# A change to a kernel

A Trainium2 kernel in Tile for eight cores. Each change is traced through the code before it is run; then its result is given, and at the end why.

## The inputs

From the reference program:

~~~python
kernel_name = 'mk_seq_postln_d1_jaxref_r4_3b8f8a'
~~~

The reference program's inputs, by name, type and shape, before any split over the cores:

~~~text
L0_attn_hidden_states: bfloat16 [8, 512, 512]
L0_attn_in_proj_w: bfloat16 [2048, 512]
L0_attn_conv_w: bfloat16 [1024, 4]
L0_attn_conv_b: bfloat16 [1024]
L0_attn_x_proj_w: bfloat16 [64, 1024]
L0_attn_dt_proj_w: bfloat16 [1024, 32]
L0_attn_dt_proj_b: bfloat16 [1024]
L0_attn_A_log: bfloat16 [1024, 16]
L0_attn_D: bfloat16 [1024]
L0_attn_out_proj_w: bfloat16 [512, 1024]
L0_ffn_gate_w: bfloat16 [8, 512]
L0_ffn_expert_w: bfloat16 [8, 512, 512]
L0_ffn_expert_b: bfloat16 [8, 512]
~~~

## The kernel

This version passes the check below.

~~~python
from concourse import mybir
import concourse.bass as bass
F32 = mybir.dt.float32
BF = mybir.dt.bfloat16
FH = mybir.dt.float16
AF = mybir.ActivationFunctionType
ALU = mybir.AluOpType
AX = ("core_a", "core_b", "hbm")
T = 128
NCH = 4
M = 8
NS = 16
NG = NCH * M * 4
def input_shard_spec():
    return {
        "L0_attn_hidden_states": (AX, None, None),
        "L0_ffn_expert_w": (AX, None, None),
        "L0_attn_out_proj_w": (None, AX),
    }
def kernel(tc, ins, outs):
    nc = tc.nc
    PS = bass.MemoryType.PSUM
    g = {k.split("_", 2)[2] if k.startswith("L0_attn") or k.startswith("L0_ffn") else k: v for k, v in ins.items()}
    hid, w_in, conv_w, conv_b = g["hidden_states"], g["in_proj_w"], g["conv_w"], g["conv_b"]
    w_x, w_dt, b_dt, A_log, D_, w_o = g["x_proj_w"], g["dt_proj_w"], g["dt_proj_b"], g["A_log"], g["D"], g["out_proj_w"]
    gate_w, ew, eb = g["gate_w"], g["expert_w"], g["expert_b"]
    out = outs[0]
    groups = [list(range(8))]
    from contextlib import ExitStack
    with ExitStack() as st:
        pool = lambda name, bufs, **k: st.enter_context(tc.tile_pool(name=name, bufs=bufs, **k))
        cst = pool("cst", 1)
        stg = pool("stg", 2)
        wk = pool("wk", 2)
        wk1 = pool("wk1", 1)
        wk3 = pool("wk3", 3)
        dr = pool("dr", 2, space=bass.MemoryType.DRAM)
        pA = pool("pA", 2, space=PS)
        pB = pool("pB", 2, space=PS)
        pY = pool("pY", 1, space=PS)
        pM = pool("pM", 3, space=PS)
        st.enter_context(tc.manual_schedule(engines=None))
        x_sb = cst.tile([128, NCH, 512], BF, name="x_sb")
        ident = cst.tile([128, 128], BF, name="ident")
        identh = cst.tile([128, 128], FH, name="identh")
        ones = cst.tile([128, T], BF, name="ones")
        cw16 = cst.tile([128, M, 5], BF, name="cw16")
        cw = cst.tile([128, M, 5], F32, name="cw")
        smallw = wk3.tile([128, 2048], BF, name="h")
        xpn = smallw[:, 0:1024]
        dtn = smallw[:, 1024:2048].rearrange("p (m k) -> p m k", m=M)
        al = cst.tile([128, M, NS], BF, name="al")
        A32 = cst.tile([128, M, NS], F32, name="A32")
        D16 = cst.tile([128, M], BF, name="D16")
        gwn = wk.tile([128, 512], BF, name="te")
        ebp = cst.tile([128, 512], BF, name="ebp")
        bias1 = cst.tile([128, 1], F32, name="bias1")
        g16 = cst.tile([128, 128], BF, name="g16")
        wT = cst.tile([128, 4, 2048], BF, name="wT")
        wall = cst.tile([128, 8, 5, 512], BF, name="wall")
        Dw = cst.tile([128, M, 5, 128], BF, name="Dw")
        DA = cst.tile([128, M, NS, 128], BF, name="DA")
        DD = cst.tile([128, M, 128], BF, name="DD")
        xpT = cst.tile([128, M, 128], BF, name="xpT")
        dtT = cst.tile([128, 1024], BF, name="dtT")
        gwT = cst.tile([128, 4, 128], BF, name="gwT")
        hl = cst.tile([128, M, NS], BF, name="hl")
        NDA = 4
        dAb = [cst.tile([128, 4, T], F32, name=f"dA{i}") for i in range(NDA)]
        py4 = pY.tile([128, 4, T], F32, name="py4")
        wxs = stg.tile([128, 8, 512], BF, name="stg")
        wzs = stg.tile([128, 8, 512], BF, name="stg")
        nc.sync.dma_start(out=x_sb[:, 0, :], in_=hid[0, 0:128, :])
        for i in range(2):
            nc.sync.dma_start(out=wxs[:, 4 * i:4 * i + 4, :], in_=w_in[512 * i:512 * i + 512, :].rearrange("(m p) k -> p m k", p=128))
        nc.scalar.dma_start(out=cw16[:, :, 0:4], in_=conv_w[:, :].rearrange("(m p) k -> p m k", p=128))
        nc.scalar.dma_start(out=cw16[:, :, 4:5], in_=conv_b[:].rearrange("(m p o) -> p m o", p=128, o=1))
        nc.scalar.dma_start(out=al[:], in_=A_log[:, :].rearrange("(m p) n -> p m n", p=128))
        nc.gpsimd.memset(ident[:], 1.0)
        nc.gpsimd.affine_select(out=ident[:], in_=ident[:], pattern=[[-1, 128]], compare_op=ALU.is_equal, fill=0.0, base=0, channel_multiplier=1)
        nc.gpsimd.memset(smallw[:], 0.0)
        nc.gpsimd.memset(bias1[:], 1.0)
        nc.gpsimd.affine_select(out=bias1[:], in_=bias1[:], pattern=[[0, 1]], compare_op=ALU.is_equal, fill=0.0, base=-32, channel_multiplier=1)
        nc.gpsimd.memset(gwn[:], 0.0)
        nc.gpsimd.memset(ones[:], 1.0)
        nc.gpsimd.tensor_copy(identh[:], ident[:])
        for i in range(NDA):
            nc.gpsimd.memset(dAb[i][:, :, 0:1], 0.0)
        nc.scalar.dma_start(out=xpn[0:32, :], in_=w_x[0:32, :])
        nc.scalar.dma_start(out=xpn[64:80, :], in_=w_x[48:64, :])
        nc.scalar.dma_start(out=xpn[96:112, :], in_=w_x[32:48, :])
        nc.scalar.dma_start(out=dtn[:, :, 0:32], in_=w_dt[:, :].rearrange("(m p) k -> p m k", p=128))
        nc.scalar.dma_start(out=dtn[:, :, 32:33], in_=b_dt[:].rearrange("(m p o) -> p m o", p=128, o=1))
        nc.sync.dma_start(out=D16[:], in_=D_[:].rearrange("(m p) -> p m", p=128))
        for i in range(2):
            nc.sync.dma_start(out=wzs[:, 4 * i:4 * i + 4, :], in_=w_in[1024 + 512 * i:1536 + 512 * i, :].rearrange("(m p) k -> p m k", p=128))
        nc.sync.dma_start(out=x_sb[:, 1:4, :], in_=hid[0, 128:512, :].rearrange("(c p) k -> p c k", p=128))
        nc.sync.dma_start(out=gwn[0:8, :], in_=gate_w[:, :])
        alt = [0]
        def pmt(dt=F32, shape=(4, 128)):
            if wide[0]:
                alt[0] = (alt[0] + 1) % 7
                p, nm = [(pM, "pm"), (pA, "pa"), (pM, "pm"), (pB, "pb"), (pM, "pm"), (pA, "pa"), (pB, "pb")][alt[0]]
                return p.tile([128, *shape], dt, name=nm)
            return pM.tile([128, *shape], dt, name="pm")
        wide = [True]
        def acopy(d, s):
            nc.scalar.copy(d, s)
        def vcopy(d, s):
            nc.vector.tensor_copy(d, s)
        def transpose4(dst, srcs, ev, dt=BF):
            p = pmt(dt)
            for j, s in enumerate(srcs):
                nc.tensor.transpose(p[:, j, :], s, (ident if dt == BF else identh)[:])
            ev(dst, p[:])
        def load_exp_ln():
            nc.scalar.add_instruction(mybir.InstLoadActFuncSet(name=nc.get_next_instruction_name(), act_func_set_id=6, engine=mybir.EngineType.Activation))
        def prep_w(half, m, ev):
            src = wzs if half else wxs
            mm = half * 8 + m
            transpose4(wT[:, :, mm * 128:(mm + 1) * 128], [src[:, m, kt * 128:(kt + 1) * 128] for kt in range(4)], ev)
        def prep_Dw(hf):
            for m in range(hf * 4, hf * 4 + 4):
                for k in range(5):
                    nc.vector.tensor_scalar(out=Dw[:, m, k, :], in0=ident[:], scalar1=cw[:, m, k:k + 1], scalar2=None, op0=ALU.mult)
        def prep_xpT(hf, ev):
            transpose4(xpT[:, hf * 4:hf * 4 + 4, :], [xpn[:, (hf * 4 + j) * 128:(hf * 4 + j + 1) * 128] for j in range(4)], ev)
        def prep_dtT(hf, ev):
            transpose4(dtT[:, hf * 512:(hf + 1) * 512].rearrange("p (j d) -> p j d", j=4), [dtn[:, hf * 4 + j, :] for j in range(4)], ev)
        def prep_DA_v(m):
            for n in range(NS):
                nc.vector.tensor_scalar(out=DA[:, m, n, :], in0=ident[:], scalar1=A32[:, m, n:n + 1], scalar2=None, op0=ALU.mult)
        def prep_DA_p(m):
            nc.gpsimd.tensor_tensor(out=DA[:, m], in0=ident[:].unsqueeze(1).to_broadcast([128, NS, 128]),
                                    in1=A32[:, m].unsqueeze(2).to_broadcast([128, NS, 128]), op=ALU.mult)
        def prep_DD():
            nc.gpsimd.tensor_tensor(out=DD[:], in0=ident[:].unsqueeze(1).to_broadcast([128, M, 128]),
                                    in1=D16[:].unsqueeze(2).to_broadcast([128, M, 128]), op=ALU.mult)
        own = {}
        def own_load():
            own["n"] = stg.tile([128, 8, 512], BF, name="stg")
            nc.sync.dma_start(out=own["n"][:, 0:4, :], in_=ew[0].rearrange("(a p) k -> p a k", p=128))
            nc.sync.dma_start(out=own["n"][:, 4, :].rearrange("p (a k) -> p a k", a=4), in_=w_o[:, :].rearrange("(a p) k -> p a k", p=128))
            nc.sync.dma_start(out=ebp[0:8, :], in_=eb[:, :])
            own["t"] = stg.tile([128, 8, 512], BF, name="stg")
        def own_T(i):
            n, t = own["n"], own["t"]
            if i < 4:
                srcs = [n[:, a, i * 128:(i + 1) * 128] for a in range(4)]
            else:
                srcs = [n[:, 4, a * 128:(a + 1) * 128] for a in range(4)]
            transpose4(t[:, i, :].rearrange("p (a o) -> p a o", a=4), srcs, acopy)
        def own_send():
            with tc.collective(replica_groups=groups, shared_outs=[wall[:]], sems=1) as cc:
                (recv,) = cc.sems
                inc = cc.remote_dma_broadcast_einops(wall[:], own["t"][:, 0:5, :], remote_sem=recv, repeat="R p a f -> S p R a f")
                cc.wait_inc(recv, inc, acquire=[wall[:]])
        def prep_gate():
            transpose4(gwT[:], [gwn[:, kt * 128:(kt + 1) * 128] for kt in range(4)], acopy)
        S = [dict() for _ in range(NCH)]
        def pro_xT(c):
            s = S[c]
            s["xT"] = wk1.tile([128, 4, T], BF, name="xT")
            transpose4(s["xT"][:], [x_sb[:, c, kt * 128:(kt + 1) * 128] for kt in range(4)], acopy)
            s["xin"] = wk.tile([128, M, 3 + T], FH, name="xin")
            if c == 0:
                nc.gpsimd.memset(s["xin"][:, :, 0:3], 0.0)
            else:
                nc.gpsimd.tensor_copy(s["xin"][:, :, 0:3], S[c - 1]["xin"][:, :, T:T + 3])
        def mm_w(c, p, j, m):
            for kt in range(4):
                nc.tensor.matmul(p[:, j, :], wT[:, kt, m * 128:(m + 1) * 128], S[c]["xT"][:, kt, :], start=(kt == 0), stop=(kt == 3))
        def pro_in(c, i, ev=acopy):
            s = S[c]
            if i % 2 == 0:
                s["pin"] = pmt()
            p = s["pin"]
            for j in (2 * (i % 2), 2 * (i % 2) + 1):
                mm_w(c, p, j, (i // 2) * 4 + j)
            if i % 2:
                hf = i // 2
                ev(s["xin"][:, hf * 4:hf * 4 + 4, 3:3 + T], p[:])
        def pro_conv(c, i):
            s = S[c]
            if i % 2 == 0:
                s["pc", i // 2] = pmt()
            p = s["pc", i // 2]
            for j in (2 * (i % 2), 2 * (i % 2) + 1):
                m = (i // 2) * 4 + j
                for k in range(4):
                    nc.tensor.matmul(p[:, j, :], Dw[:, m, k, :], s["xin"][:, m, k:k + T], start=(k == 0), stop=False)
                nc.tensor.matmul(p[:, j, :], Dw[:, m, 4, :], ones[:], start=False, stop=True)
        def pro_z(c, i):
            s = S[c]
            if i % 2 == 0:
                s["pz", i // 2] = pmt()
            for j in (2 * (i % 2), 2 * (i % 2) + 1):
                mm_w(c, s["pz", i // 2], j, 8 + (i // 2) * 4 + j)
        def silu_x(c, hf):
            s = S[c]
            if hf == 0:
                s["xc"] = wk.tile([128, M, T], FH, name="xc")
            nc.scalar.activation(s["xc"][:, hf * 4:hf * 4 + 4, :], s["pc", hf][:], AF.Silu)
        def silu_z(c, hf):
            s = S[c]
            if hf == 0:
                s["sz"] = wk.tile([128, M, T], FH, name="sz")
            nc.scalar.activation(s["sz"][:, hf * 4:hf * 4 + 4, :], s["pz", hf][:], AF.Silu)
        def pro_silu(c):
            silu_x(c, 0)
            silu_x(c, 1)
            pro_z(c, 2)
            pro_z(c, 3)
            silu_z(c, 0)
            silu_z(c, 1)
            load_exp_ln()
        def pro_xp(c):
            s = S[c]
            xc = s["xc"]
            p = pmt(F32, (512,))
            for m in range(M):
                nc.tensor.matmul(p[:, 0:T], xpT[:, m, :], xc[:, m, :], start=(m == 0), stop=(m == M - 1))
            for m in range(M):
                nc.tensor.matmul(p[:, T:T + NS], xc[:, m, :], xpT[:, m, 96:112], start=(m == 0), stop=(m == M - 1))
            s["dtC"] = wk.tile([128, T], BF, name="dtC")
            nc.scalar.activation(s["dtC"][:], p[:, 0:T], AF.Identity, bias=bias1[:])
            s["BT"] = wk.tile([128, NS], F32, name="BT")
            nc.scalar.copy(s["BT"][:], p[:, T:T + NS])
            cd = dr.tile([NS, T], BF, name="cd")
            nc.sync.dma_start(out=cd[:], in_=s["dtC"][64:80, :])
            s["Cb"] = wk.tile([128, NS, T], BF, name="Cb")
            nc.sync.dma_start(out=s["Cb"][:], in_=cd[:].partition_broadcast(128))
        def pro_Bd(c, q):
            s = S[c]
            if q == 0:
                s["Bd"] = wk.tile([128, NS, T], BF, name="Bd")
            if c == 0:
                for n in range(4 * q, 4 * q + 4):
                    nc.vector.tensor_scalar(out=s["Bd"][:, n, :], in0=ident[:], scalar1=s["BT"][:, n:n + 1], scalar2=None, op0=ALU.mult)
            else:
                nc.gpsimd.tensor_tensor(out=s["Bd"][:, 4 * q:4 * q + 4, :], in0=ident[:].unsqueeze(1).to_broadcast([128, 4, 128]),
                                        in1=s["BT"][:, 4 * q:4 * q + 4].unsqueeze(2).to_broadcast([128, 4, 128]), op=ALU.mult)
        def pro_dt(c, hf):
            s = S[c]
            if hf == 0:
                s["dl"] = wk.tile([128, M, T], BF, name="dl")
            p = pmt()
            for j in range(4):
                m = hf * 4 + j
                nc.tensor.matmul(p[:, j, :], dtT[:, m * 128:(m + 1) * 128], s["dtC"][:], start=True, stop=True)
            a = wk.tile([128, 4, T], F32, name="spa")
            nc.scalar.activation(a[:], p[:], AF.Abs)
            nc.scalar.activation(a[:], a[:], AF.Exp, scale=-1.0)
            nc.scalar.activation(a[:], a[:], AF.Ln, bias=1.0)
            s["spp", hf] = (p, a)
        def pro_sp(c, hf):
            s = S[c]
            p, a = s["spp", hf]
            sl = slice(hf * 4, hf * 4 + 4)
            nc.vector.scalar_tensor_tensor(out=s["dl"][:, sl, :], in0=p[:], scalar=0.0, in1=a[:], op0=ALU.max, op1=ALU.add)
            u = wk.tile([128, 4, T], BF, name="u")
            nc.vector.tensor_tensor(out=u[:], in0=s["dl"][:, sl, :], in1=s["xc"][:, sl, :], op=ALU.mult)
            s["u", hf] = u
        def pro_u(c, hf):
            s = S[c]
            if hf == 0:
                s["uT"] = wk.tile([128, 1024], BF, name="uT")
            transpose4(s["uT"][:, hf * 512:(hf + 1) * 512].rearrange("p (j d) -> p j d", j=4), [s["u", hf][:, j, :] for j in range(4)], acopy)
        def pro_da0(c):
            s = S[c]
            e = wk1.tile([128, M, NS], F32, name="e0")
            nc.gpsimd.tensor_tensor(out=e[:], in0=A32[:], in1=s["dl"][:, :, 0:1].to_broadcast([128, M, NS]), op=ALU.mult)
            s["da0"] = wk1.tile([128, M, NS], F32, name="da0")
            nc.scalar.activation(s["da0"][:], e[:], AF.Exp)
        gt = {}
        def g_pa(G):
            c, m, q = G // 32, (G // 4) % 8, G % 4
            s = S[c]
            pa = pA.tile([128, 4, T], F32, name="pa")
            for j in range(4):
                nc.tensor.matmul(pa[:, j, :], DA[:, m, 4 * q + j, :], s["dl"][:, m, :], start=True, stop=True)
            s["pa", m, q] = pa
        def g_exp(G):
            c, m, q = G // 32, (G // 4) % 8, G % 4
            dA = dAb[G % NDA]
            nc.scalar.activation(dA[:, :, 1:], S[c]["pa", m, q][:, :, 1:], AF.Exp)
        def g_pb(G):
            c, m, q = G // 32, (G // 4) % 8, G % 4
            s = S[c]
            pb = pB.tile([128, 4, T], F32, name="pb")
            nc.tensor.matmul(pb[:].rearrange("p a t -> p (a t)"), s["uT"][:, m * 128:(m + 1) * 128],
                             s["Bd"][:, 4 * q:4 * q + 4, :].rearrange("p a t -> p (a t)"), start=True, stop=(c == 0))
            if c > 0:
                nc.tensor.matmul(pb[:, :, 0], ident[:], gt[c, m][:, 4 * q:4 * q + 4], start=False, stop=True)
            s["pb", m, q] = pb
        def g_gt(c, m):
            if 0 < c < NCH:
                gt[c, m] = wk.tile([128, NS], BF, name="gt")
                nc.gpsimd.tensor_tensor(out=gt[c, m][:], in0=S[c]["da0"][:, m, :], in1=hl[:, m, :], op=ALU.mult)
        def g_scan(G):
            c, m, q = G // 32, (G // 4) % 8, G % 4
            s = S[c]
            if q == 0:
                s["h", m] = wk3.tile([128, NS, T], BF, name="h")
            nc.vector.tensor_tensor_scan(s["h", m][:, 4 * q:4 * q + 4, :].rearrange("p a t -> p (a t)"),
                                         dAb[G % NDA][:].rearrange("p a t -> p (a t)"), s["pb", m, q][:].rearrange("p a t -> p (a t)"),
                                         0.0, ALU.mult, ALU.add)
        def g_prod(G):
            c, m, q = G // 32, (G // 4) % 8, G % 4
            s = S[c]
            h = s["h", m]
            pr = wk3.tile([128, 8, T], BF, name="pr")
            k = 4 * (q - 1)
            nc.gpsimd.tensor_tensor(out=pr[:], in0=h[:, k:k + 8, :], in1=s["Cb"][:, k:k + 8, :], op=ALU.mult)
            s["pr", m, q] = pr
            if q == 3 and c + 1 < NCH:
                nc.gpsimd.tensor_copy(hl[:, m, :], h[:, :, T - 1])
        def g_py(G, half):
            c, m, q = G // 32, (G // 4) % 8, G % 4
            s = S[c]
            py = py4[:, m % 4, :]
            if q == 1 and half == 0:
                nc.tensor.matmul(py, DD[:, m, :], s["xc"][:, m, :], start=True, stop=False)
            for j in range(4 * half, 4 * half + 4):
                nc.tensor.matmul(py, ident[:], s["pr", m, q][:, j, :], start=False, stop=(q == 3 and j == 7))
        def g_gate(c, m):
            s = S[c]
            if m == 0:
                s["yg"] = wk1.tile([128, M, T], BF, name="yg")
            nc.vector.tensor_tensor(out=s["yg"][:, m, :], in0=py4[:, m % 4, :], in1=s["sz"][:, m, :], op=ALU.mult)
        def ln_stats(src, eps=1e-5):
            st6 = wk.tile([128, 6], F32, name="st6")
            mv = wk.tile([128, 2], F32, name="mv")
            rs = wk.tile([128, 2], F32, name="rs")
            ve = wk.tile([128, 2], F32, name="ve")
            nc.vector.bn_stats(st6[:], src)
            nc.vector.bn_aggr(mv[:], st6[:])
            nc.vector.tensor_scalar(out=ve[:, 0:1], in0=mv[:, 1:2], scalar1=eps, scalar2=None, op0=ALU.add)
            nc.vector.tensor_scalar(out=ve[:, 1:2], in0=mv[:, 0:1], scalar1=-1.0, scalar2=None, op0=ALU.mult)
            nc.scalar.activation(rs[:, 0:1], ve[:, 0:1], AF.Ln)
            nc.scalar.activation(rs[:, 0:1], rs[:, 0:1], AF.Exp, scale=-0.5)
            nc.scalar.activation(rs[:, 1:2], ve[:, 1:2], AF.Copy, scale=rs[:, 0:1])
            return rs
        def ln_apply(dst, src, rs):
            nc.scalar.activation(dst, src, AF.Identity, bias=rs[:, 1:2], scale=rs[:, 0:1])
        def epi_out(c, i):
            s = S[c]
            if i == 0:
                s["po"] = pmt(F32, (512,))
                nc.tensor.matmul(s["po"][:], ident[:], x_sb[:, c, :], start=True, stop=False)
            for m in ((0, 1), (2, 3, 4), (5, 6, 7))[i]:
                nc.tensor.matmul(s["po"][:], s["yg"][:, m, :], wall[:, m, 4, :], start=False, stop=(m == M - 1))
        def epi_ln1(c):
            s = S[c]
            s["rs1"] = ln_stats(s["po"][:])
            s["x1"] = wk1.tile([128, 512], FH, name="x1")
            ln_apply(s["x1"][:], s["po"][:], s["rs1"])
        def epi_x1T(c):
            s = S[c]
            s["x1T"] = wk1.tile([128, 4, T], FH, name="x1T")
            transpose4(s["x1T"][:], [s["x1"][:, kt * 128:(kt + 1) * 128] for kt in range(4)], acopy, FH)
        def epi_gate1(c):
            s = S[c]
            p = pmt(F32, (512,))
            for kt in range(4):
                nc.tensor.matmul(p[:, 0:8], s["x1T"][:, kt, :], gwT[:, kt, 0:8], start=(kt == 0), stop=(kt == 3))
            lg = wk1.tile([128, 8], F32, name="lg")
            nc.vector.tensor_copy(lg[:], p[:, 0:8])
            t8 = wk1.tile([128, 8], F32, name="t8")
            nc.vector.max(t8[:], lg[:])
            nm = wk1.tile([128, 1], F32, name="nm")
            nc.vector.tensor_scalar(out=nm[:], in0=t8[:, 0:1], scalar1=-1.0, scalar2=None, op0=ALU.mult)
            e8 = wk1.tile([128, 8], F32, name="e8")
            nc.scalar.activation(e8[:], lg[:], AF.Exp, bias=nm[:])
            s["gate"] = (lg, t8, e8)
        def epi_gate2(c):
            s = S[c]
            lg, t8, e8 = s["gate"]
            ge = wk.tile([128, 8], F32, name="ge")
            sm = wk.tile([128, 1], F32, name="sm")
            nc.vector.scalar_tensor_tensor(out=ge[:], in0=lg[:], scalar=t8[:, 1:2], in1=e8[:], op0=ALU.is_ge, op1=ALU.mult, accum_out=sm[:])
            nc.vector.reciprocal(sm[:], sm[:])
            nc.vector.tensor_scalar(out=ge[:], in0=ge[:], scalar1=sm[:], scalar2=None, op0=ALU.mult)
            s["ge"] = ge
            nc.vector.tensor_copy(g16[:, 0:8], ge[:])
        def epi_gate3(c):
            s = S[c]
            pt = pmt(BF)
            nc.tensor.transpose(pt[:, 0, :], g16[:], ident[:])
            s["gT"] = wk1.tile([128, 128], BF, name="gT")
            nc.scalar.copy(s["gT"][:], pt[:, 0, :])
        def epi_moe_mm(c, e):
            s = S[c]
            p = pmt(F32, (512,))
            for kt in range(4):
                nc.tensor.matmul(p[:], s["x1T"][:, kt, :], wall[:, e, kt, :], start=(kt == 0), stop=(kt == 3))
            s["pe", e] = p
        def epi_moe_ev(c, e):
            s = S[c]
            te = wk.tile([128, 512], BF, name="te")
            nc.scalar.activation(te[:], s["pe", e][:], AF.Copy, scale=s["ge"][:, e:e + 1])
            s["te", e] = te
        def epi_moe_pf(c):
            s = S[c]
            s["pf"] = pmt(F32, (512,))
            nc.tensor.matmul(s["pf"][:], identh[:], s["x1"][:], start=True, stop=False)
            nc.tensor.matmul(s["pf"][:], s["gT"][:], ebp[:], start=False, stop=False)
        def epi_moe_acc(c, e):
            s = S[c]
            nc.tensor.matmul(s["pf"][:], ident[:], s["te", e][:], start=False, stop=(e == 7))
        def epi_fin(c):
            s = S[c]
            rs = ln_stats(s["pf"][:])
            s["res"] = wk1.tile([128, 512], BF, name="res")
            ln_apply(s["res"][:], s["pf"][:], rs)
        def epi_send(c):
            s = S[c]
            ev = stg.tile([128, 8, 512], BF, name="stg")
            with tc.collective(replica_groups=groups, shared_outs=[ev[:]], sems=1) as cc:
                (recv,) = cc.sems
                inc = cc.remote_dma_broadcast_einops(ev[:], s["res"][:], remote_sem=recv, repeat="R p f -> S p R f")
                cc.wait_inc(recv, inc, acquire=[ev[:]])
            s["ev"] = ev
        def epi_store(c):
            nc.sync.dma_start(out=out[:, c * 128:(c + 1) * 128, :].rearrange("r p f -> p r f"), in_=S[c]["ev"][:])
        def U(cost, gap, f, *a):
            return (cost, gap, lambda: f(*a))
        def pro_phase1(c):
            L = [U(264, 0, pro_xT, c)]
            L += [U(528, 1 if i == 0 else 0, pro_in, c, i) for i in range(4)]
            L += [U(660, 1 if i == 0 else 0, pro_conv, c, i) for i in range(4)]
            L += [U(528, 0, pro_z, c, i) for i in range(2)]
            return L
        def pro_phase2(c):
            A = [U(1100, 1, pro_xp, c), U(264, 1, pro_dt, c, 0), U(0, 1, pro_sp, c, 0), U(264, 0, pro_dt, c, 1), U(0, 1, pro_sp, c, 1)]
            B = [U(0, 0, pro_Bd, c, 0), U(264, 1, pro_u, c, 0), U(0, 0, pro_Bd, c, 1), U(264, 0, pro_u, c, 1), U(0, 0, pro_Bd, c, 2), U(0, 0, pro_Bd, c, 3), U(0, 0, pro_da0, c)]
            return A, B
        def weave(A, B):
            out_ = []
            na, nb = len(A), len(B)
            ib = 0
            for ia, a in enumerate(A):
                out_.append(a)
                while ib * na < (ia + 1) * nb and ib < nb:
                    out_.append(B[ib])
                    ib += 1
            return out_ + B[ib:]
        def moe_units(c):
            L = []
            for e in range(8):
                L.append(U(1060, 0, epi_moe_mm, c, e))
                L.append(U(0, 0, epi_moe_ev, c, e))
                if e == 0:
                    L.append(U(530, 0, epi_moe_pf, c))
                else:
                    L.append(U(264, 0, epi_moe_acc, c, e - 1))
            L.append(U(264, 1, epi_moe_acc, c, 7))
            L.append(U(0, 0, epi_fin, c))
            return L
        def bg_list(c):
            if c == 0:
                L = []
                for m in range(8):
                    L.append(U(264, 0, prep_w, 1, m, acopy))
                L += [U(528, 1 if i == 0 else 0, pro_z, 0, i) for i in range(4)]
                L.append(U(0, 0, lambda: [silu_z(0, 0), silu_z(0, 1), load_exp_ln()]))
                L.append(U(0, 0, own_load))
                L += pro_phase1(1)
                L.append(U(1056, 1, pro_silu, 1))
                L.append(U(264, 0, prep_gate))
                L += [U(264, 0, own_T, i) for i in range(5)]
                A, B = pro_phase2(1)
                L += A + B
                L.append(U(0, 0, own_send))
                return L
            e = c - 1
            E1 = [U(800, 0, epi_out, e, 0), U(800, 0, epi_out, e, 1), U(800, 0, epi_out, e, 2), U(0, 1, epi_ln1, e)]
            E2 = [U(264, 2, epi_x1T, e), U(100, 1, epi_gate1, e), U(0, 2, epi_gate2, e), U(60, 1, epi_gate3, e)]
            if c + 1 < NCH:
                P1 = pro_phase1(c + 1)
                L = P1[0:5] + [U(0, "s6", lambda: None)] + E1[0:3] + P1[5:7] + E1[3:] + P1[7:9] + E2[0:1] + P1[9:]
                A, B = pro_phase2(c + 1)
                L += [U(1056, 0, pro_silu, c + 1)] + weave(A, E2[1:])
                L += weave(moe_units(e), B)
            else:
                L = [U(0, "s6", lambda: None)] + E1 + E2 + moe_units(e)
            L += [U(0, 2, epi_send, e), U(0, 5, epi_store, e)]
            return L
        nc.vector.tensor_copy(cw[:], cw16[:])
        prep_Dw(0)
        pro_xT(0)
        load_exp_ln()
        nc.scalar.activation(A32[:], al[:], AF.Exp)
        nc.gpsimd.tensor_scalar(out=A32[:], in0=A32[:], scalar1=-1.0, scalar2=None, op0=ALU.mult)
        for m in range(3, 6):
            prep_DA_p(m)
        prep_DD()
        for m in range(8):
            prep_w(0, m, acopy if m % 2 else vcopy)
            if m in (3, 5):
                pro_in(0, (m - 3) // 2, acopy)
            if m == 7:
                pro_in(0, 2, acopy)
                pro_in(0, 3, acopy)
        prep_Dw(1)
        prep_xpT(0, vcopy)
        prep_xpT(1, vcopy)
        for i in range(4):
            pro_conv(0, i)
        silu_x(0, 0)
        silu_x(0, 1)
        load_exp_ln()
        prep_dtT(0, vcopy)
        prep_dtT(1, vcopy)
        prep_DA_v(0)
        pro_xp(0)
        pro_dt(0, 0)
        pro_dt(0, 1)
        for q in range(4):
            pro_Bd(0, q)
        pro_sp(0, 0)
        pro_sp(0, 1)
        pro_u(0, 0)
        pro_u(0, 1)
        prep_DA_v(1)
        prep_DA_v(2)
        nc.gpsimd.memset(g16[:], 0.0)
        nc.gpsimd.memset(ebp[:], 0.0)
        for m in range(6, 8):
            prep_DA_p(m)
        wide[0] = False
        g_pa(0)
        g_pa(1)
        g_exp(0)
        g_exp(1)
        g_pa(2)
        g_pb(0)
        bg = []
        PYL = 4
        end = NG + PYL + 2
        for G in range(end):
            k = G % 32
            if k == 0 and G < NG:
                assert not bg, len(bg)
                bg = bg_list(G // 32)
                total = sum(u[0] for u in bg)
                nun = len(bg)
                spent, since, done = 0.0, 9, 0
            if G + 3 < NG:
                g_pa(G + 3)
            if G + 2 < NG:
                g_exp(G + 2)
            if G + 1 < NG:
                if (G + 1) % 4 == 0 and (G + 1) // 32 > 0:
                    pass
                g_pb(G + 1)
            if G < NG:
                g_scan(G)
                if G % 2 == 1:
                    g_prod(G)
                if G % 4 == 1 and G + 4 < NG:
                    g_gt((G + 4) // 32, ((G + 4) // 4) % 8)
            for half in range(2):
                P = G - PYL - half
                if P >= 0 and P % 2 == 1 and P < NG:
                    g_py(P, half)
                    if P % 4 == 3 and half == 1:
                        g_gate(P // 32, (P // 4) % 8)
            since += 1
            last = (k == 31 or G >= NG - 1)
            while bg:
                cost, gap, f = bg[0]
                if gap == "s6":
                    if k < 6:
                        break
                elif since < gap and not last:
                    break
                if not last and spent + cost / 2 > total * (k + 1) / 29.0 and done * 29.0 > nun * (k + 1):
                    break
                bg.pop(0)
                f()
                spent += cost
                done += 1
                since = 0
        wide[0] = True
        c = NCH - 1
        for i in range(3):
            epi_out(c, i)
        epi_ln1(c)
        epi_x1T(c)
        epi_gate1(c)
        epi_gate2(c)
        for e in range(8):
            epi_moe_mm(c, e)
            if e == 1:
                epi_gate3(c)
                epi_moe_pf(c)
            epi_moe_ev(c, e)
            if e > 1:
                epi_moe_acc(c, e - 1)
            elif e == 1:
                epi_moe_acc(c, 0)
        epi_moe_acc(c, 7)
        epi_fin(c)
        epi_send(c)
        epi_store(c)
~~~

## The check

Each version is built for the chip and then run in the instruction-level simulator with its race detector on. The run must end, and the outputs must be finite and agree with the reference within bounds. A version can fail by a data race, a semaphore race, a deadlock, NaN or inf, wrong values, a read of memory that it has not written, or a refusal by the build. The simulator fills memory that was never written with NaN and refuses most reads of bytes that still belong to an earlier tile. Tile gives a tile its slot at its first write; tiles of one tag take their slots in the order in which the code first writes them, while other ready work may be reordered; a deadlock over slots is found when the kernel is built. The race detector takes semaphore waits and drains, with what follows from them, as order. Queue order serves between TensorE's matmuls and transposes, except in the row-tile case below; on another engine it does not order a compute instruction's write after an earlier compute instruction's read, whatever the distance. It also counts as data races, when nothing orders them, two engines on one PSUM bank and 32-partition quadrant, reads included; two matmuls from different row tiles of one tiling mode into one bank and quadrant; and two Pool instructions in which different Q7 cores both read or both write the same 16 partitions, the cores being counted from each operand's start partition. A wait on an engine's compute instruction covers its earlier compute instructions. Most reads of SBUF or PSUM bytes last written under another tensor's name are refused, padding included.

## Change 1, to the kernel above

~~~diff
--- before.py
+++ after.py
@@ -46,7 +46,7 @@
         ones = cst.tile([128, T], BF, name="ones")
         cw16 = cst.tile([128, M, 5], BF, name="cw16")
         cw = cst.tile([128, M, 5], F32, name="cw")
-        smallw = wk3.tile([128, 2048], BF, name="h")
+        smallw = wk.tile([128, 2048], BF, name="h")
         xpn = smallw[:, 0:1024]
         dtn = smallw[:, 1024:2048].rearrange("p (m k) -> p m k", m=M)
         al = cst.tile([128, M, NS], BF, name="al")
@@ -65,7 +65,7 @@
         dtT = cst.tile([128, 1024], BF, name="dtT")
         gwT = cst.tile([128, 4, 128], BF, name="gwT")
         hl = cst.tile([128, M, NS], BF, name="hl")
-        NDA = 4
+        NDA = 6
         dAb = [cst.tile([128, 4, T], F32, name=f"dA{i}") for i in range(NDA)]
         py4 = pY.tile([128, 4, T], F32, name="py4")
         wxs = stg.tile([128, 8, 512], BF, name="stg")
@@ -196,23 +196,23 @@
                 s["pz", i // 2] = pmt()
             for j in (2 * (i % 2), 2 * (i % 2) + 1):
                 mm_w(c, s["pz", i // 2], j, 8 + (i // 2) * 4 + j)
+            if i == 0:
+                s["sz"] = wk.tile([128, M, T], FH, name="sz")
+            if i % 2:
+                hf = i // 2
+                acopy(s["sz"][:, hf * 4:hf * 4 + 4, :], s["pz", hf][:])
         def silu_x(c, hf):
             s = S[c]
             if hf == 0:
                 s["xc"] = wk.tile([128, M, T], FH, name="xc")
             nc.scalar.activation(s["xc"][:, hf * 4:hf * 4 + 4, :], s["pc", hf][:], AF.Silu)
-        def silu_z(c, hf):
-            s = S[c]
-            if hf == 0:
-                s["sz"] = wk.tile([128, M, T], FH, name="sz")
-            nc.scalar.activation(s["sz"][:, hf * 4:hf * 4 + 4, :], s["pz", hf][:], AF.Silu)
+        def silu_z(c):
+            sz = S[c]["sz"]
+            nc.scalar.activation(sz[:], sz[:], AF.Silu)
         def pro_silu(c):
             silu_x(c, 0)
             silu_x(c, 1)
-            pro_z(c, 2)
-            pro_z(c, 3)
-            silu_z(c, 0)
-            silu_z(c, 1)
+            silu_z(c)
             load_exp_ln()
         def pro_xp(c):
             s = S[c]
@@ -301,7 +301,7 @@
             c, m, q = G // 32, (G // 4) % 8, G % 4
             s = S[c]
             if q == 0:
-                s["h", m] = wk3.tile([128, NS, T], BF, name="h")
+                s["h", m] = wk.tile([128, NS, T], BF, name="h")
             nc.vector.tensor_tensor_scan(s["h", m][:, 4 * q:4 * q + 4, :].rearrange("p a t -> p (a t)"),
                                          dAb[G % NDA][:].rearrange("p a t -> p (a t)"), s["pb", m, q][:].rearrange("p a t -> p (a t)"),
                                          0.0, ALU.mult, ALU.add)
@@ -428,8 +428,8 @@
         def pro_phase1(c):
             L = [U(264, 0, pro_xT, c)]
             L += [U(528, 1 if i == 0 else 0, pro_in, c, i) for i in range(4)]
-            L += [U(660, 1 if i == 0 else 0, pro_conv, c, i) for i in range(4)]
-            L += [U(528, 0, pro_z, c, i) for i in range(2)]
+            L += [U(528, 0, pro_z, c, i) for i in range(4)]
+            L += [U(660, 0, pro_conv, c, i) for i in range(4)]
             return L
         def pro_phase2(c):
             A = [U(1100, 1, pro_xp, c), U(264, 1, pro_dt, c, 0), U(0, 1, pro_sp, c, 0), U(264, 0, pro_dt, c, 1), U(0, 1, pro_sp, c, 1)]
@@ -463,10 +463,10 @@
                 for m in range(8):
                     L.append(U(264, 0, prep_w, 1, m, acopy))
                 L += [U(528, 1 if i == 0 else 0, pro_z, 0, i) for i in range(4)]
-                L.append(U(0, 0, lambda: [silu_z(0, 0), silu_z(0, 1), load_exp_ln()]))
+                L.append(U(0, "hole3", lambda: [silu_z(0), load_exp_ln()]))
                 L.append(U(0, 0, own_load))
                 L += pro_phase1(1)
-                L.append(U(1056, 1, pro_silu, 1))
+                L.append(U(0, "hole4", pro_silu, 1))
                 L.append(U(264, 0, prep_gate))
                 L += [U(264, 0, own_T, i) for i in range(5)]
                 A, B = pro_phase2(1)
@@ -478,12 +478,12 @@
             E2 = [U(264, 2, epi_x1T, e), U(100, 1, epi_gate1, e), U(0, 2, epi_gate2, e), U(60, 1, epi_gate3, e)]
             if c + 1 < NCH:
                 P1 = pro_phase1(c + 1)
-                L = P1[0:5] + [U(0, "s6", lambda: None)] + E1[0:3] + P1[5:7] + E1[3:] + P1[7:9] + E2[0:1] + P1[9:]
+                L = P1[0:5] + [U(0, "s8", lambda: None)] + E1[0:3] + P1[5:9] + E1[3:] + P1[9:11] + E2[0:1] + P1[11:]
                 A, B = pro_phase2(c + 1)
-                L += [U(1056, 0, pro_silu, c + 1)] + weave(A, E2[1:])
+                L += [U(0, "hole4", pro_silu, c + 1)] + weave(A, E2[1:])
                 L += weave(moe_units(e), B)
             else:
-                L = [U(0, "s6", lambda: None)] + E1 + E2 + moe_units(e)
+                L = [U(0, "s8", lambda: None)] + E1 + E2 + moe_units(e)
             L += [U(0, 2, epi_send, e), U(0, 5, epi_store, e)]
             return L
         nc.vector.tensor_copy(cw[:], cw16[:])
@@ -529,16 +529,20 @@
         for m in range(6, 8):
             prep_DA_p(m)
         wide[0] = False
-        g_pa(0)
-        g_pa(1)
-        g_exp(0)
-        g_exp(1)
-        g_pa(2)
+        LE = NDA - 2
+        npa = 0
+        exp_done = {-1: 0.0, -2: 0.0}
+        act_free = 0.0
+        for n in range(2):
+            g_pa(n)
+            g_exp(n)
+            exp_done[n] = 0.0
+            npa += 1
         g_pb(0)
         bg = []
         PYL = 4
-        end = NG + PYL + 2
-        for G in range(end):
+        GTL = 3
+        for G in range(NG + PYL + GTL + 1):
             k = G % 32
             if k == 0 and G < NG:
                 assert not bg, len(bg)
@@ -546,14 +550,16 @@
                 total = sum(u[0] for u in bg)
                 nun = len(bg)
                 spent, since, done = 0.0, 9, 0
-            if G + 3 < NG:
-                g_pa(G + 3)
-            if G + 2 < NG:
-                g_exp(G + 2)
             if G + 1 < NG:
-                if (G + 1) % 4 == 0 and (G + 1) // 32 > 0:
-                    pass
                 g_pb(G + 1)
+            emitted = 0
+            while npa < NG and npa <= G + LE and emitted < 2 and (exp_done[npa - 2] <= G + 0.5 or npa <= G + 1):
+                g_pa(npa)
+                g_exp(npa)
+                act_free = max(act_free, G) + 0.45
+                exp_done[npa] = act_free
+                npa += 1
+                emitted += 1
             if G < NG:
                 g_scan(G)
                 if G % 2 == 1:
@@ -564,21 +570,26 @@
                 P = G - PYL - half
                 if P >= 0 and P % 2 == 1 and P < NG:
                     g_py(P, half)
-                    if P % 4 == 3 and half == 1:
-                        g_gate(P // 32, (P // 4) % 8)
+            P = G - PYL - GTL
+            if P >= 0 and P % 4 == 0:
+                g_gate((P - 1) // 32, ((P - 1) // 4) % 8) if P > 0 else None
             since += 1
             last = (k == 31 or G >= NG - 1)
             while bg:
                 cost, gap, f = bg[0]
-                if gap == "s6":
-                    if k < 6:
+                hole = 0
+                if gap == "s8":
+                    if k < 8:
                         break
+                elif isinstance(gap, str):
+                    hole = int(gap[4:])
                 elif since < gap and not last:
                     break
                 if not last and spent + cost / 2 > total * (k + 1) / 29.0 and done * 29.0 > nun * (k + 1):
                     break
                 bg.pop(0)
                 f()
+                act_free = max(act_free, G) + hole
                 spent += cost
                 done += 1
                 since = 0
~~~

### Trace

1. Hunks in order.
 - `smallw` moves from `wk3` to `wk`, tag `h`.
 - `NDA` goes from 4 to 6, adding two `dA` tiles.
 - `pro_z` copies each PSUM half into `sz` (FP16). `silu_z(c)` then runs in place over all of `sz`, and `pro_silu` no longer issues z matmuls.
 - `s["h", m]` moves to `wk`, two slots.
 - `pro_phase1` now lists xT, 4 in, 4 z, 4 conv.
 - `bg_list` gets "hole3", "hole4" and "s8", with new P1 slices.
 - `g_pa`/`g_exp` are issued by a `while` with lookahead `LE = 4`.
 - `g_gate` moves to `P = G - PYL - GTL`, and the loop gains trips. `act_free` is Python bookkeeping.

2. Space. The third `h` slot, 2048 × 2 = 4096 B per partition, leaves. Two `dA` tiles of 4 × 128 × 4 = 2048 B arrive, 4096 B. The change is zero. `smallw` has the same 4096 B, so the tag size does not grow. PSUM pools are untouched.

3. Tag `h` with two slots. `smallw` is written first, then h(0,0) takes the other slot, then h(0,1) needs `smallw` released. Its readers `prep_xpT` and `prep_dtT` are issued before the main loop. Later, h(m+2) is first written at scan 4(m+2). The readers of h(m), `g_prod` at q=1 and q=3 and the `hl` copy, were issued at 4m+1 and 4m+3. Each release precedes its taker, so no cycle arises.

4. `dAb` ring. Does an exp overwrite a tile not yet scanned? The `while` allows `npa <= G + 4`, before `g_scan(G)`. Group G+4 takes index (G+4)%6, last used by group G-2, whose scan was issued at trip G-2. Column 0 of all six tiles is zeroed by `for i in range(NDA)`, and exp writes `1:`. Both parts of each tile are therefore written before the scan.

5. Does the throttle leave a scan without its exp? Before G=0, `npa` = 2. At any G, `npa <= G + 1` bypasses the time test, so after the loop `npa >= G+2`. At G=127 all 128 groups exist. `exp_done[npa - 2]` always has its key. `pA` has two slots: pa(n) needs pa(n-2), whose exp was issued right after its matmuls. `pb(G+1)` needs the slot of pb(G-1), scanned the trip before.

6. Gate shift. For m with last group P-1, `g_py` halves fall at G=P+3 and P+4, and the gate at P+7. Meanwhile `g_py` of m+1 starts at P+5 with `start=True` in the same bank. The Trainium skill's PSUM page says a first matmul clears bits over the bank, not data. Group m ended at P+4, so its sums survive. Slot m%4 is next written by m+4, 16 trips after m began at P+5. At P+7 the code issues `g_py(P+3, 0)` and then the gate. Tile orders two engines on one bank within a tensor, so this neither collides nor loops. The last gate is P=128, G=135, inside `range(136)`, giving c=3, m=7.

7. `yg` has one slot. gate(c,7) falls at G=32(c+1)+7; gate(c+1,0) rewrites the slot at k=11, before that trip's background. The three `epi_out` units are safe if issued between k=8 and k=10; issued much later, the DVE gate would wait on PE work queued behind matmuls that need later scans.
 - For c=1,2 total cost is 7128+2400+424+1628+528+11122 = 23230, 801 per trip, with 63 units. At k=8 the limit is 7209. Five units with cost 2376 are done, "s8" pops, and the three `epi_out` reach 4776. All are issued at k=8.
 - For c=3 the total is 13946; at k=8 the limit is 4328 and 1600+400 is below it. All three go at k=8.
 The window is met.

8. First `sz`. gate(0,0) comes at G=11 and needs `S[0]["sz"]` after Silu. Chunk 0: total 15092, 520.4 per trip, 47 units, 1.62 per trip. Popping by both tests: k=0 to 3 finish the eight `prep_w`; k=4 and k=5 give one `pro_z` each; k=6 gives two (done 12). At k=7, 12 is not above 12.97, so `silu_z(0)` pops. That precedes G=11. Both halves were copied by `pro_z` i=1 and i=3 first.

9. `sz` slots. sz(c+1) is first written by the copy in `pro_z(c+1,1)` during chunk c, in P1[5:9], after "s8", so k>=8. The old holder sz(c-1) has its last reader gate(c-1,7) at k=7 of chunk c. The release is earlier in code. For chunk 0, sz(0) and sz(1) have separate slots.

10. Chunk 0 tail. g_pa(32) can now be issued at G=28, g_gt for m=0 at G=29 needs `da0`, and g_pb(32) comes at G=31. Continuing the pacing: conv ends and `pro_silu` pops at k=16, own_T ends at k=20, `pro_xp` at 21, `pro_dt` 0 at 22, `pro_sp` 0 and `pro_dt` 1 at 23, `pro_sp` 1 and Bd0 at 24, both `pro_u` at 25, Bd3 and `da0` at 27, `own_send` at 28. All reads have earlier writers. For c=1,2, ln1 falls at k=9, x1T, the last conv units and `pro_silu` at 11, sp0 at 17 and sp1 at 19. `da0` is unit index 57, and 57 is below 2.172 × 27, so it pops by k=26. The `assert not bg` holds because k=31 sets `last`, and "s8" no longer blocks then.

11. `pM` with three slots. Chunk c order: pin0, pin1, po, pz0, pz1, ln1 (frees po), pc0, x1T, pc1, then Silu. pz tiles are freed by their own copy. At most pc0, pc1 and x1T, or po with one pz, are held together; x1T's copy follows at once. No request precedes its own release. `pro_xp` comes after both pc tiles are read.

12. Operands and tables. `acopy` is ACT reading fp32 PSUM into FP16 SBUF; the in-place Silu uses one identical access pattern. `load_exp_ln()` follows Silu in both places, and copies, which the Trainium skill's ScalarE page lists as present in every table set, sit around it. Rounding z to FP16 before Silu is a half-precision change of an already FP16 result. `silu_z` has only its two callers, both changed; `end` has no other use.

13. Weighing. The riskiest access is gate(c,0) taking the single `yg` slot at k=11. It closes on `if k < 8` together with the pacing that issues all `epi_out` at k=8. The new `sz` slot closes on the same line. No fault was found, so the forecast is a pass. What doubt is left lies in the hand-counted pacing.

Verdict before the run: it passes the check (chance of passing: 92 in 100).

### Result

The version passed the check.

## Why change 1 passed

A near version deadlocked:

~~~text
concourse.bass_interp.DeadlockException: Deadlock detected!
Tile sz_1453 (needed by I-1462, InstTensorCopy from kernel.py::108) is waiting for a slot of tag 'sz' (without tag= or offset=, a tile's tag is its name) of pool 'wk' (bufs=2); all of that tag's slots are held by sz_665, sz_860.
Tile pa_1499 (needed by I-1500, InstMatmult from kernel.py::281) is waiting for a slot of tag 'pa' (without tag= or offset=, a tile's tag is its name) of pool 'pA' (bufs=2); all of that tag's slots are held by pa_1466, pa_1484.
If the tiles on a line above must be live at the same time, raise bufs= for their tag or give some of them another tag.
[cut]
~~~

From that version to this one:

~~~diff
--- before.py
+++ after.py
@@ -479,5 +479,5 @@
             if c + 1 < NCH:
                 P1 = pro_phase1(c + 1)
-                L = P1[0:7] + [U(0, "s8", lambda: None)] + E1[0:3] + P1[7:9] + E1[3:] + P1[9:11] + E2[0:1] + P1[11:]
+                L = P1[0:5] + [U(0, "s8", lambda: None)] + E1[0:3] + P1[5:9] + E1[3:] + P1[9:11] + E2[0:1] + P1[11:]
                 A, B = pro_phase2(c + 1)
                 L += [U(0, "hole4", pro_silu, c + 1)] + weave(A, E2[1:])
~~~

The tightest place is the two-slot tag `sz` once the gate has moved later. `pro_z(c + 1, 1)` now writes `sz` for chunk c+1 through `acopy(s["sz"][:, hf * 4:hf * 4 + 4, :], s["pz", hf][:])`. For c=1,2 the slot it takes holds the tile of chunk c-1, whose last reader is `g_gate(c-1, 7)`. With `PYL = 4` and `GTL = 3` that gate is issued at P=32c, so G=32c+7, k=7.

The "s8" entry holds everything behind it until k=8. In this version `P1[0:5]`, xT and the four `pro_in`, stands before it, and all four `pro_z` stand behind it, in `P1[5:9]`. The copy therefore follows the release.

The near version put `P1[0:7]` before "s8", which adds `pro_z` 0 and 1. The copy could then be issued before k=8, ahead of the gate that frees the slot. Its message shows this: an `InstTensorCopy` needs `sz_1453` while `sz_665` and `sz_860` hold both slots. `pa_1499` waits as well, likely because the later exps stand behind the stuck copy on ScalarE. The rule comes from the message and from the kernel's `tc.manual_schedule(engines=None)`, which keeps every engine's instructions in code order.

On a chip. No chip run of this version is shown, and a pass in the simulator leaves that open.

The trace in hindsight. The forecast was right. Step 9 decided it: first copy at k>=8, last reader at k=7; the near version's message confirms that dependence.

Step 6 is false: "Slot m%4 is next written by m+4, 16 trips after m began at P+5". With P the end of m's groups, P+5 is the first `g_py` of m+1; m begins at P+1, so m+4 begins at P+17, still after the gate at P+7.

Step 11's "No request precedes its own release" is asserted rather than traced for every `pM` tile; the pass settles that for the build. The result also settles the hand-counted pacing as far as the slots of `yg` and `sz` go.

To carry over. When a change moves a tile's last reader later or its first writer earlier under a tag with few slots, compare the trip that issues the releasing read with the trip that issues the next first write, gate entries of the work list included.
